# A change to a kernel

A Trainium2 kernel in Tile for eight cores. Each change is traced through the code before it is run; then its result is given, and at the end why.

## The inputs

From the reference program:

~~~python
kernel_name = 'mk_adaln_ffn_d2_seqx_r4_bd82c9'
~~~

The reference program's inputs, by name, type and shape, before any split over the cores:

~~~text
x: bfloat16 [64, 64, 1024]
cond_128: bfloat16 [64, 128]
fside_S_0: bfloat16 [64]
L0_cond_weight: bfloat16 [64, 16, 9]
L0_cond_c_weight: bfloat16 [64, 128]
L0_ffn_W_base: bfloat16 [1024, 1024]
L0_ffn_b_base: bfloat16 [1024]
L0_ffn_W_router: bfloat16 [8, 1024]
L0_ffn_lora_A: bfloat16 [8, 16, 1024]
L0_ffn_lora_B: bfloat16 [8, 1024, 16]
L1_cond_W0: bfloat16 [128, 128]
L1_cond_b0: bfloat16 [128]
L1_cond_W1: bfloat16 [128, 128]
L1_cond_b1: bfloat16 [128]
L1_cond_W2: bfloat16 [128, 8]
L1_cond_b2: bfloat16 [8]
L1_cond_weight: bfloat16 [8, 64, 64, 1]
L1_cond_bias_k: bfloat16 [8, 64]
L1_ffn_W_base: bfloat16 [1024, 1024]
L1_ffn_b_base: bfloat16 [1024]
L1_ffn_W_gate: bfloat16 [8, 1024]
L1_ffn_W_thr: bfloat16 [1024]
L1_ffn_b_thr: bfloat16 [1]
L1_ffn_A_w: bfloat16 [8, 16, 1024]
L1_ffn_B_w: bfloat16 [8, 1024, 16]
~~~

## The kernel

This version passes the check below.

~~~python
from concourse import mybir
import concourse.bass as bass
from contextlib import ExitStack
from concourse.libnrt import PhysicalAddress, get_dma_mask_from_physical, logical_to_physical_core_id
BF = mybir.dt.bfloat16
F32 = mybir.dt.float32
ALU = mybir.AluOpType
ACTF = mybir.ActivationFunctionType
AX = mybir.AxisListType
ALL = ("core_a", "core_b", "hbm")
P = 128
NS = 8
C = 64
L = 1024
KB = 8
XW = 1032
NA = 17
ND0 = KB * NA + L + P
CUT0 = [0, KB * NA + 2 * P, KB * NA + 5 * P, ND0]
PA = 652
PB = 640
GO = 140
BIG = 3.0e38
CHUNKS = [(q, h * 512, 512) for q in range(2) for h in range(2)] + [(2, 0, 512), (2, 512, 256), (2, 768, 256)]
CHUNKS += [(3, h * 256, 256) for h in range(4)]
def input_shard_spec():
    return {
        "x": (ALL, None, None),
        "cond_128": (ALL, None),
        "L0_ffn_W_base": (ALL, None),
        "L0_ffn_W_router": (ALL, None),
        "L0_ffn_lora_A": (ALL, None, None),
        "L0_ffn_lora_B": (None, ALL, None),
        "L1_ffn_W_base": (None, ALL),
        "L1_ffn_W_gate": (None, ALL),
        "L1_ffn_W_thr": (ALL,),
        "L1_ffn_A_w": (None, None, ALL),
        "L1_ffn_B_w": (None, ALL, None),
    }
def kernel(tc, ins, outs):
    nc = tc.nc
    out = outs[0]
    groups = [list(range(8))]
    x = ins["x"]
    with (
        tc.sbuf_pool(name="const", bufs=1) as cp,
        tc.sbuf_pool(name="small", bufs=4) as sp,
        tc.psum_pool(name="pm", bufs=6) as pm,
        tc.psum_pool(name="ph", bufs=1) as ph,
        tc.psum_pool(name="pt", bufs=1) as pt,
        ExitStack() as stack,
    ):
        w0 = [cp.tile([P, 8, b - a], BF, name=f"w0_{a}") for a, b in zip(CUT0, CUT0[1:])]
        wta = cp.tile([P, KB, PA], BF, name="wta")
        wtb = cp.tile([P, KB, PB], BF, name="wtb")
        land = [cp.tile([P, 8, n], BF, name=f"land{i}") for i, (_, _, n) in enumerate(CHUNKS)]
        nch = len(CHUNKS)
        cc = stack.enter_context(tc.collective(
            replica_groups=groups, shared_outs=[*(t[:] for t in w0 + [wta, wtb] + land)], sems=nch + 5,
        ))
        order = stack.enter_context(tc.manual_schedule())
        xx = [cp.tile([P, 2, XW], BF, name=f"xx{q}") for q in range(4)]
        xr = cp.tile([P, 4, L], BF, name="xr")
        def pad(q):
            nc.vector.memset(xx[q][:, :, 0:4], 0.0)
            nc.vector.memset(xx[q][:, :, 1026:XW], 0.0)
        pad(0)
        zero = cp.tile([P, 256], BF, name="zero")
        nc.vector.memset(zero[:], 0.0)
        junk = cp.tile([P, 1], F32, name="junk")
        nc.scalar.activation(junk[:], zero[:, 0:1], ACTF.Gelu)
        def warm(n):
            pw = ph.tile([P, 512], F32, name="h")
            for _ in range(n):
                nc.tensor.matmul(pw[:, 0:256], lhsT=zero[:, 0:P], rhs=zero[:], start=True, stop=True)
        warm(7)
        pad(1)
        ident = cp.tile([P, P], BF, name="ident")
        nc.gpsimd.memset(ident[:], 1.0)
        nc.gpsimd.affine_select(
            out=ident[:], in_=ident[:], compare_op=ALU.is_equal, fill=0.0, base=0,
            pattern=[[-1, P]], channel_multiplier=1,
        )
        ones = cp.tile([1, P], BF, name="ones")
        nc.vector.memset(ones[:], 1.0)
        kmask = cp.tile([P, 8], BF, name="kmask")
        def build_kmask():
            nc.gpsimd.memset(kmask[:], 1.0)
            nc.gpsimd.affine_select(
                out=kmask[:], in_=kmask[:], compare_op=ALU.is_ge, fill=0.0, base=0,
                pattern=[[-8, 8]], channel_multiplier=1,
            )
            nc.gpsimd.affine_select(
                out=kmask[:], in_=kmask[:], compare_op=ALU.is_ge, fill=0.0, base=7,
                pattern=[[8, 8]], channel_multiplier=-1,
            )
        def load_x(eng, q, z):
            eng.dma_start(
                out=xx[q][z:P:2, :, 4 - z:4 - z + L], in_=x[2 * q:2 * q + 2].rearrange("n c l -> c n l")
            )
        def load_r(q):
            nc.sync.dma_start(out=xr[:, q, :], in_=x[2 * q:2 * q + 2].rearrange("n c l -> (n c) l"))
        cwn = cp.tile([C, 16, 9], BF, name="cwn")
        wn0 = cp.tile([P, L], BF, name="wn0")
        an0 = cp.tile([NA, L], BF, name="an0")
        wn1 = cp.tile([P, 8, P], BF, name="wn1")
        an1 = cp.tile([P, P], BF, name="an1")
        rn1 = cp.tile([9, P], BF, name="rn1")
        bn = [cp.tile([P, 8, 16], BF, name=f"bn{i}") for i in range(2)]
        condn = cp.tile([NS, P], BF, name="condn")
        ccwn = cp.tile([C, P], BF, name="ccwn")
        fsb = cp.tile([P, C], BF, name="fsb")
        wc0 = cp.tile([P, P], BF, name="wc0")
        wc1 = cp.tile([P, P], BF, name="wc1")
        wc2 = cp.tile([P, 8], BF, name="wc2")
        bc0 = cp.tile([P, 1], BF, name="bc0")
        bc1 = cp.tile([P, 1], BF, name="bc1")
        b2b = cp.tile([P, 8], BF, name="b2b")
        wk = cp.tile([P, 4, C], BF, name="wk")
        bk = cp.tile([P, C], BF, name="bk")
        nc.vector.memset(bk[:], 0.0)
        bth = cp.tile([P, 1], BF, name="bth")
        brow = cp.tile([1, 2, L], BF, name="brow")
        bb = [cp.tile([P, L], BF, name=f"bb{i}") for i in range(2)]
        nc.sync.dma_start(out=wn0[:], in_=ins["L0_ffn_W_base"][:, :])
        nc.scalar.dma_start(out=an0[0:16, :], in_=ins["L0_ffn_lora_A"].rearrange("e r d -> (e r) d"))
        nc.sync.dma_start(out=an0[16:17, :], in_=ins["L0_ffn_W_router"][:, :])
        nc.scalar.dma_start(out=cwn[:], in_=ins["L0_cond_weight"][:, :, :])
        load_x(nc.sync, 0, 0)
        load_x(nc.scalar, 0, 1)
        load_x(nc.sync, 1, 0)
        load_x(nc.scalar, 1, 1)
        nc.sync.dma_start(out=bn[0][:], in_=ins["L0_ffn_lora_B"].rearrange("e o r -> o e r"))
        nc.gpsimd.dma_start(out=condn[:], in_=ins["cond_128"][:, :])
        nc.gpsimd.dma_start(out=ccwn[:], in_=ins["L0_cond_c_weight"][:, :])
        nc.gpsimd.dma_start(out=fsb[:], in_=ins["fside_S_0"][:].partition_broadcast(P))
        def gather(j, dst, src):
            sem = cc.sems[nch + j]
            inc = cc.remote_dma_broadcast_einops(dst[:], src, remote_sem=sem, repeat="R p f -> S p R f")
            cc.wait_inc(sem, inc, acquire=[dst[:]])
        pay0 = cp.tile([P, ND0], BF, name="pay0")
        pay1 = cp.tile([P, PA + PB], BF, name="pay1")
        nc.vector.memset(pay1[:, P + 9:GO], 0.0)
        def gather0(j):
            gather(j, w0[j], pay0[:, CUT0[j]:CUT0[j + 1]])
        def strided(t, kb):
            o = kb // 4 * 512 + 3 - kb % 4
            return t[:, o:o + 509:4]
        def shard_w0(kbs, copy):
            tw = pm.tile([P, 8, P], BF, name="mm")
            n = len(kbs)
            for j, kb in enumerate(kbs):
                nc.tensor.transpose(tw[:, j, :], strided(wn0, kb), ident[:])
            o = KB * NA + kbs[0] * P
            copy(pay0[:, o:o + n * P], tw[:, 0:n, :].rearrange("p a b -> p (a b)"))
        def shard_a0():
            ta = pt.tile([P, KB, NA + 1], BF, name="t")
            for kb in range(KB):
                nc.tensor.transpose(ta[:, kb, 0:NA], strided(an0, kb), ident[0:NA, 0:NA])
            nc.vector.tensor_copy(pay0[:, 0:KB * NA].rearrange("p (k a) -> p k a", a=NA), ta[:, :, 0:NA])
        def shard_b(i, dst):
            tb = pt.tile([P, P], BF, name="t")
            nc.tensor.transpose(tb[:], bn[i][:].rearrange("o e r -> o (e r)"), ident[:])
            nc.vector.tensor_copy(dst, tb[:])
        def shard_w1():
            tw = pm.tile([P, 8, P], BF, name="mm")
            for b in range(8):
                nc.tensor.transpose(tw[:, b, :], wn1[:, b, :], ident[:])
            for h in range(2):
                c = GO + 512 * h
                dst = pay1[:, c:c + 512].rearrange("d (p b) -> d b p", b=8)
                nc.scalar.copy(dst, tw[:, :, 64 * h:64 * h + 64])
        def shard_a1():
            ta = pt.tile([P, P + 16], BF, name="t")
            nc.tensor.transpose(ta[:, 0:P], an1[:], ident[:])
            nc.tensor.transpose(ta[:, P:P + 9], rn1[:], ident[0:9, 0:9])
            nc.vector.tensor_copy(pay1[:, 0:P + 9], ta[:, 0:P + 9])
        cwd = cp.tile([C, 10, 16, 2], BF, name="cwd")
        nc.vector.memset(cwd[:], 0.0)
        cw = cp.tile([P, 14, 16], BF, name="cw")
        nc.vector.memset(cw[:], 0.0)
        shard_w0([0, 1], nc.vector.tensor_copy)
        shard_a0()
        shard_w0([2, 3, 4], nc.scalar.copy)
        shard_w0([5, 6, 7], nc.scalar.copy)
        gather0(0)
        tct = pt.tile([P, 80], BF, name="t")
        nc.tensor.transpose(tct[:, 0:8], condn[:], ident[0:8, 0:8])
        nc.tensor.transpose(tct[:, 8:72], ccwn[:], ident[0:C, 0:C])
        ct = cp.tile([P, 72], BF, name="ct")
        nc.vector.tensor_copy(ct[:], tct[:, 0:72])
        condT, ccwT = ct[:, 0:8], ct[:, 8:72]
        for z in range(2):
            nc.vector.tensor_copy(cwd[:, 1 - z:10 - z, :, z], cwn[:].rearrange("c i k -> c k i"))
        gather0(1)
        warm(2)
        tcw = ph.tile([P, 10, 16], F32, name="h")
        for a in range(10):
            for g in range(4):
                nc.tensor.matmul(
                    tcw[32 * g:32 * g + 32, a, :], lhsT=cwd[:, a].rearrange("c i z -> c (i z)"),
                    rhs=ident[0:C, 16 * g:16 * g + 16], start=True, stop=True,
                )
        nc.vector.tensor_copy(cw[:, 2:12, :], tcw[:])
        sbc = cp.tile([P, NS * C], F32, name="sbc")
        ps = ph.tile([P, NS, C], F32, name="h")
        for n in range(NS):
            nc.tensor.matmul(ps[:, n, :], lhsT=ct[:, n:n + 1].to_broadcast([P, P]), rhs=ccwT, start=True, stop=True)
        nc.vector.tensor_tensor(
            sbc[:].rearrange("p (n c) -> p n c", c=C), ps[:], fsb[:].unsqueeze(1).to_broadcast([P, NS, C]), op=ALU.add
        )
        y0 = [cp.tile([P, KB, P], BF, name=f"y0_{q}") for q in range(4)]
        def conv(q):
            pcv = [pm.tile([P, 2, 2, C], F32, name="mm") for _ in range(4)]
            for s in range(2):
                for h in range(2):
                    for m in range(6):
                        o = 512 * h + 2 * m
                        for g in range(4):
                            r = slice(32 * g, 32 * g + 32)
                            nc.tensor.matmul(
                                pcv[g][:, s, h, :], lhsT=xx[q][r, s, o:o + 509:4],
                                rhs=cw[r, 2 * m:2 * m + 4, :].rearrange("p f c -> p (f c)"),
                                start=(m == 0), stop=(m == 5),
                            )
            bias = sbc[:, q * P:(q + 1) * P].rearrange("p (s g c) -> p s g c", s=2, g=4)
            dst = y0[q][:].rearrange("p k (s g c) -> p s k g c", s=2, g=4)
            for g in range(4):
                nc.vector.tensor_tensor(
                    dst[:, :, :, g, :], pcv[g][:].rearrange("p s h (f c) -> p s (h f) c", c=16),
                    bias[:, :, g, :].unsqueeze(2).to_broadcast([P, 2, KB, 16]), op=ALU.add,
                )
        conv(0)
        nc.gpsimd.dma_start(out=brow[:, 0, :], in_=ins["L0_ffn_b_base"][:].rearrange("(a l) -> a l", a=1))
        nc.gpsimd.dma_start(out=wc0[:], in_=ins["L1_cond_W0"][:, :])
        nc.gpsimd.dma_start(out=bc0[:], in_=ins["L1_cond_b0"][:].rearrange("(p a) -> p a", a=1))
        def gather_p2():
            shard_b(0, pay0[:, ND0 - P:ND0])
            gather0(2)
        def later_loads():
            pad(2)
            pad(3)
            load_r(0)
            load_x(nc.sync, 2, 0)
            load_x(nc.sync, 2, 1)
            nc.sync.dma_start(out=wn1[:], in_=ins["L1_ffn_W_base"].rearrange("(p b) d -> p b d", b=8))
            load_r(1)
            nc.sync.dma_start(out=an1[:], in_=ins["L1_ffn_A_w"].rearrange("e r d -> (e r) d"))
            nc.sync.dma_start(out=rn1[0:8, :], in_=ins["L1_ffn_W_gate"][:, :])
            nc.sync.dma_start(out=rn1[8:9, :], in_=ins["L1_ffn_W_thr"][:].rearrange("(a c) -> a c", a=1))
            nc.sync.dma_start(out=bn[1][:], in_=ins["L1_ffn_B_w"].rearrange("e o r -> o e r"))
            load_x(nc.sync, 3, 0)
            load_x(nc.sync, 3, 1)
            load_r(2)
            load_r(3)
            nc.gpsimd.dma_start(out=wc1[:], in_=ins["L1_cond_W1"][:, :])
            nc.gpsimd.dma_start(out=bc1[:], in_=ins["L1_cond_b1"][:].rearrange("(p a) -> p a", a=1))
            nc.gpsimd.dma_start(out=wc2[:], in_=ins["L1_cond_W2"][:, :])
            nc.gpsimd.dma_start(out=b2b[:], in_=ins["L1_cond_b2"][:].partition_broadcast(P))
            nc.gpsimd.dma_start(
                out=wk[:], in_=ins["L1_cond_weight"].rearrange("(a k) o i z -> (k o) a (i z)", k=2)
            )
            nc.gpsimd.dma_start(out=bk[0:8, :], in_=ins["L1_cond_bias_k"][:, :])
            nc.gpsimd.dma_start(out=bth[:], in_=ins["L1_ffn_b_thr"][:].partition_broadcast(P))
            nc.gpsimd.dma_start(out=brow[:, 1, :], in_=ins["L1_ffn_b_base"][:].rearrange("(a l) -> a l", a=1))
            build_kmask()
        def spread_bias(i):
            for h in range(0, L, 512):
                pb = pm.tile([P, 512], F32, name="mm")
                nc.tensor.matmul(pb[:], lhsT=ones[:], rhs=brow[:, i, h:h + 512], start=True, stop=True)
                nc.scalar.copy(bb[i][:, h:h + 512], pb[:])
        def residual(eng, q):
            eng.tensor_tensor(xr[:, q, :], xr[:, q, :], bb[0][:], op=ALU.add)
        h1 = cp.tile([P, 8], BF, name="h1")
        h2 = cp.tile([P, 8], BF, name="h2")
        wkd = cp.tile([P, 4, 2, C], BF, name="wkd")
        wkT = cp.tile([P, 8, C], BF, name="wkT")
        lg = cp.tile([P, 8, 8], F32, name="lg")
        lmx = cp.tile([P, 8], F32, name="lmx")
        lsm = cp.tile([P, 8], F32, name="lsm")
        att = cp.tile([P, 8, 8], F32, name="att")
        attb = cp.tile([P, P], BF, name="attb")
        attP = cp.tile([P, 4, 8], F32, name="attP")
        nbth = cp.tile([P, 1], F32, name="nbth")
        krep = cp.tile([P, 16, 8], BF, name="krep")
        bkn = cp.tile([P, C], BF, name="bkn")
        bkd = cp.tile([P, NS, C], BF, name="bkd")
        def hidden(w, b, src, dst):
            pz = ph.tile([P, 8], F32, name="h")
            nc.tensor.matmul(pz[:], lhsT=w[:], rhs=src, start=True, stop=True)
            nc.scalar.activation(dst[:], pz[:], ACTF.Gelu, bias=b[:])
        def att_logits():
            p3 = ph.tile([P, 8, 8], F32, name="h")
            for n in range(NS):
                nc.tensor.matmul(
                    p3[:, n, :], lhsT=h2[:, n:n + 1].to_broadcast([P, P]), rhs=wc2[:], start=True, stop=True
                )
            nc.vector.tensor_tensor(lg[:], p3[:], b2b[:].unsqueeze(1).to_broadcast([P, 8, 8]), op=ALU.add)
            nc.vector.reduce_max(lmx[:], lg[:], axis=AX.X)
            nc.vector.tensor_tensor(lg[:], lg[:], lmx[:].unsqueeze(2).to_broadcast([P, 8, 8]), op=ALU.subtract)
            nc.scalar.activation(lg[:], lg[:], ACTF.Exp)
            nc.vector.tensor_copy(wkd[:], wk[:].unsqueeze(2).to_broadcast([P, 4, 2, C]))
            nc.vector.reduce_sum(lsm[:], lg[:], axis=AX.X)
            nc.vector.reciprocal(lsm[:], lsm[:])
            nc.vector.tensor_tensor(att[:], lg[:], lsm[:].unsqueeze(2).to_broadcast([P, 8, 8]), op=ALU.mult)
            nc.vector.memset(attb[:, C:P], 0.0)
            nc.vector.tensor_copy(attb[:, 0:C], att[:].rearrange("p n k -> p (n k)"))
            av = att[:].rearrange("p (q s) k -> p q s k", s=2)
            nc.vector.tensor_copy(attP[0:C], av[0:C, :, 0, :])
            nc.vector.tensor_copy(attP[C:P], av[C:P, :, 1, :])
            nc.vector.tensor_scalar(nbth[:], bth[:], -1.0, None, op0=ALU.mult)
            nc.gpsimd.tensor_copy(krep[:], ident[:, 0:8].unsqueeze(1).to_broadcast([P, 16, 8]))
        def att_weights():
            twk = pt.tile([P, 4, 2, C], BF, name="t")
            for a in range(4):
                nc.tensor.transpose(
                    twk[:, a].rearrange("p k o -> p (k o)"), wkd[:, a].rearrange("p d i -> p (d i)"), ident[:]
                )
            nc.scalar.copy(wkT[:], twk[:].rearrange("p a k o -> p (a k) o"))
            pbk = ph.tile([P, C], F32, name="h")
            nc.tensor.matmul(
                pbk[:], lhsT=krep[:].rearrange("p n k -> p (n k)"), rhs=bk[:], start=True, stop=True
            )
            nc.scalar.copy(bkn[:], pbk[:])
            nc.gpsimd.tensor_tensor(
                bkd[:], bkn[:].unsqueeze(1).to_broadcast([P, NS, C]),
                kmask[:].unsqueeze(2).to_broadcast([P, NS, C]), op=ALU.mult,
            )
        aggb = cp.tile([P, NS * C], F32, name="aggb")
        attT = cp.tile([P, P], BF, name="attT")
        def aggb_1():
            tat = pt.tile([P, P], BF, name="t")
            nc.tensor.transpose(tat[:], attb[:], ident[:])
            nc.scalar.copy(attT[:], tat[:])
        def aggb_2():
            pab = pm.tile([P, NS * C], F32, name="mm")
            nc.tensor.matmul(pab[:], lhsT=attT[:], rhs=bkd[:].rearrange("p n o -> p (n o)"), start=True, stop=True)
            nc.scalar.copy(aggb[:], pab[:])
        prod = cp.tile([P, 4, C, 8], F32, name="prod")
        aggw = cp.tile([P, 4, C], F32, name="aggw")
        aggd = cp.tile([P, 4, 2, C], BF, name="aggd")
        def agg_prod(eng, q):
            eng.tensor_tensor(
                prod[:, q], wkT[:].rearrange("p k o -> p o k"),
                attP[:, q].unsqueeze(1).to_broadcast([P, C, 8]), op=ALU.mult,
            )
        def agg_sum(q):
            nc.vector.reduce_sum(aggw[:, q], prod[:, q], axis=AX.X)
            nc.vector.tensor_copy(aggd[0:C, q, 0, :], aggw[0:C, q])
            nc.vector.tensor_copy(aggd[C:P, q, 1, :], aggw[C:P, q])
        zf8 = cp.tile([P, 8], F32, name="zf8")
        nc.vector.memset(zf8[:], 0.0)
        def lora_a(layer, yt):
            hp = ph.tile([P, P + 16], F32, name="h")
            for kb in range(KB):
                if layer == 0:
                    o, w = hp[:, 0:P + 8].rearrange("p (e a) -> p e a", a=NA), w0[0][:, :, kb * NA:(kb + 1) * NA]
                else:
                    o, w = hp[:, 0:P + 9], wta[:, kb, 0:P + 9]
                nc.tensor.matmul(o, lhsT=yt[:, kb, :], rhs=w, start=(kb == 0), stop=(kb == KB - 1))
            return hp
        def gates(layer, hp, between=lambda: None):
            ex = sp.tile([P, 8], F32, name="ex")
            w = sp.tile([P, 8], F32, name="w")
            ws = sp.tile([P, 1], F32, name="ws")
            nmx = sp.tile([P, 1], F32, name="nmx")
            if layer == 0:
                hv = hp[:, 0:P + 8].rearrange("p (e a) -> p e a", a=NA)
                lt, hv = hv[:, :, 16], hv[:, :, 0:16]
            else:
                lt, hv = hp[:, P:P + 8], hp[:, 0:P].rearrange("p (e r) -> p e r", r=16)
            if layer == 0:
                m8 = sp.tile([P, 8], F32, name="m8")
                nc.vector.max(m8[:], lt)
                nc.vector.tensor_scalar(nmx[:], m8[:, 0:1], -1.0, None, op0=ALU.mult)
                nc.scalar.activation(ex[:], lt, ACTF.Exp, bias=nmx[:])
                nc.vector.memset(m8[:, 2:8], BIG)
                mr = sp.tile([P, 8], F32, name="mr")
                nc.vector.match_replace(mr[:], m8[:], lt, BIG)
                nc.vector.scalar_tensor_tensor(
                    w[:], mr[:], BIG, ex[:], op0=ALU.is_ge, op1=ALU.mult, accum_out=ws[:]
                )
            else:
                es = sp.tile([P, 1], F32, name="es")
                ez = sp.tile([P, 1], F32, name="ez")
                nc.scalar.activation(ez[:], hp[:, P + 8:P + 9], ACTF.Exp, bias=nbth[:], scale=-1.0)
                nc.vector.reduce_max(nmx[:], lt, axis=AX.X, negate=True)
                nc.scalar.activation(ex[:], lt, ACTF.Exp, bias=nmx[:], accum_out=es[:])
                nc.vector.tensor_scalar(ez[:], ez[:], 1.0, 8.0, op0=ALU.add, op1=ALU.mult)
                nc.vector.reciprocal(ez[:], ez[:])
                between()
                nc.vector.tensor_tensor(es[:], es[:], ez[:], op=ALU.mult)
                nc.vector.scalar_tensor_tensor(
                    w[:], ex[:], es[:], zf8[:], op0=ALU.subtract, op1=ALU.max, accum_out=ws[:]
                )
                nc.vector.scalar_tensor_tensor(ws[:], ws[:], 0.0, ws[:], op0=ALU.is_equal, op1=ALU.add)
            rs = sp.tile([P, 1], F32, name="rs")
            nc.vector.reciprocal(rs[:], ws[:])
            hw = sp.tile([P, 8, 16], BF, name="hw")
            nc.vector.scalar_tensor_tensor(
                hw[:], hv, rs[:],
                w[:].unsqueeze(2).to_broadcast([P, 8, 16]), op0=ALU.mult, op1=ALU.mult,
            )
            return hw
        class Ffn:
            def __init__(self, layer, yt, pieces, evict):
                self.layer, self.yt, self.pieces, self.evict = layer, yt, pieces, evict
                self.accs = {}
            def down(self):
                self.hp = lora_a(self.layer, self.yt)
            def gate(self, *between):
                self.hw = gates(self.layer, self.hp, *between)
            def base(self, i, lo=0, hi=KB):
                c0, n = self.pieces[i]
                if lo == 0:
                    self.accs[i] = pm.tile([P, 512], F32, name="mm")
                acc = self.accs[i][:, 0:n]
                if self.layer == 0:
                    acc = acc.rearrange("p (r o) -> p r o", o=P)
                for kb in range(lo, hi):
                    if self.layer == 0:
                        j = 0 if kb < 2 else 1 if kb < 5 else 2
                        o = KB * NA + kb * P - CUT0[j]
                        w = w0[j][:, c0 // P:(c0 + n) // P, o:o + P]
                    else:
                        w = wta[:, kb, GO + c0:GO + c0 + n] if c0 < 512 else wtb[:, kb, c0 - 512:c0 - 512 + n]
                    nc.tensor.matmul(acc, lhsT=self.yt[:, kb, :], rhs=w, start=(kb == 0), stop=False)
            def turn(self):
                ht = pt.tile([P, P], BF, name="t")
                nc.tensor.transpose(ht[:], self.hw[:].rearrange("p e r -> p (e r)"), ident[:])
                self.hT = sp.tile([P, P], BF, name="hT")
                nc.scalar.mul(self.hT[:], ht[:], 2.0)
            def finish(self, i, evicts=None):
                c0, n = self.pieces[i]
                acc = self.accs[i][:, 0:n]
                b = w0[2][:, c0 // P:(c0 + n) // P, 3 * P:4 * P] if self.layer == 0 else wtb[:, c0 // P:(c0 + n) // P, 512:PB]
                nc.tensor.matmul(
                    acc.rearrange("p (r o) -> p r o", o=P), lhsT=self.hT[:], rhs=b, start=False, stop=True
                )
                for d, m in evicts or [(0, n)]:
                    self.evict(acc[:, d:d + m], c0 + d, m)
                return acc, c0
        x1 = [cp.tile([P, L], BF, name=f"x1_{q}") for q in range(4)]
        x1b = [cp.tile([P, L], BF, name=f"x1b_{q}") for q in range(4)]
        def layer0(q):
            def evict(acc, c0, n):
                nc.vector.tensor_tensor(x1[q][:, c0:c0 + n], acc, xr[:, q, c0:c0 + n], op=ALU.add)
            return Ffn(0, y0[q], [(0, 512), (512, 512)], evict)
        def add_b1(eng, q, lo=0, hi=L):
            eng.tensor_tensor(x1b[q][:, lo:hi], x1[q][:, lo:hi], bb[1][:, lo:hi], op=ALU.add)
        def mix(q, lo=0, hi=KB, n=4):
            for k0 in range(lo, hi, n):
                pcv = pm.tile([P, 4, P], F32, name="mm")
                for b in range(n):
                    nc.tensor.matmul(
                        pcv[:, b, :], lhsT=x1[q][:, (k0 + b) * P:(k0 + b + 1) * P],
                        rhs=aggd[:, q].rearrange("p d o -> p (d o)"), start=True, stop=True,
                    )
                nc.vector.tensor_tensor(
                    y0[q][:, k0:k0 + n, :], pcv[:, 0:n, :],
                    aggb[:, q * P:(q + 1) * P].unsqueeze(1).to_broadcast([P, n, P]), op=ALU.add,
                )
        def layer1(q):
            def evict(acc, c0, n):
                for i, (cq, d0, m) in enumerate(CHUNKS):
                    if cq == q and c0 <= d0 < c0 + n:
                        nc.vector.tensor_tensor(
                            land[i][:, 0, :], acc[:, d0 - c0:d0 - c0 + m], x1b[q][:, d0:d0 + m], op=ALU.add
                        )
            pieces = [(0, 512), (512, 512)], [(0, 512), (512, 256), (768, 256)], [(c, 256) for c in range(0, L, 256)]
            return Ffn(1, y0[q], pieces[max(0, q - 1)], evict)
        f0 = [layer0(q) for q in range(4)]
        f1 = [layer1(q) for q in range(4)]
        nc.vector.memset(aggd[:], 0.0)
        def first(f, mixed=None, extra=()):
            f.base(0, 0, 6)
            if mixed is not None:
                mix(mixed)
            for e in extra:
                e()
            f.base(0, 6, 8)
        def second(f, nxt=None):
            f.base(1, 0, 2)
            f.turn()
            f.base(1, 2, 4)
            f.finish(0)
            if nxt:
                nxt.down()
                nxt.gate()
            f.base(1, 4, 8)
            f.finish(1)
        fa, fb = f0[0], f0[1]
        warm(6)
        fa.down()
        fa.base(0, 0, 2)
        fa.base(1, 0, 2)
        fa.gate()
        conv(1)
        gather_p2()
        later_loads()
        fa.base(0, 2, 5)
        fa.turn()
        fa.base(1, 2, 5)
        fb.down()
        fb.base(0, 0, 2)
        fb.base(1, 0, 2)
        fb.gate()
        spread_bias(0)
        fb.base(0, 2, 5)
        fb.turn()
        fb.base(1, 2, 5)
        residual(nc.vector, 0)
        fa.base(0, 5, 8)
        fa.finish(0)
        fa.base(1, 5, 8)
        fa.finish(1)
        conv(2)
        residual(nc.vector, 1)
        fb.base(0, 5, 8)
        fb.finish(0)
        fb.base(1, 5, 8)
        shard_w1()
        shard_a1()
        gather(3, wta, pay1[:, 0:PA])
        fb.finish(1)
        f0[2].down()
        f0[2].gate()
        hidden(wc0, bc0, condT, h1)
        f0[2].base(0, 0, 4)
        shard_b(1, pay1[:, PA + 512:PA + PB])
        gather(4, wtb, pay1[:, PA:PA + PB])
        hidden(wc1, bc1, h1[:], h2)
        residual(nc.gpsimd, 2)
        f0[2].base(0, 4, 8)
        f0[2].turn()
        f0[2].base(1, 0, 4)
        conv(3)
        att_logits()
        f0[2].finish(0)
        f0[3].down()
        f0[3].gate()
        f0[2].base(1, 4, 8)
        att_weights()
        spread_bias(1)
        for q in range(4):
            agg_prod(nc.gpsimd, q)
        f0[2].finish(1)
        f0[3].base(0, 0, 6)
        residual(nc.vector, 3)
        aggb_1()
        agg_sum(0)
        f0[3].base(0, 6, 8)
        f0[3].turn()
        f0[3].base(1, 0, 2)
        aggb_2()
        f0[3].base(1, 2, 4)
        f0[3].finish(0)
        mix(0)
        f0[3].base(1, 4, 6)
        f1[0].down()
        f1[0].gate()
        f0[3].base(1, 6, 8)
        f0[3].finish(1)
        add_b1(nc.gpsimd, 0)
        add_b1(nc.gpsimd, 1)
        agg_sum(1)
        first(f1[0], 1, [lambda: agg_sum(2)])
        second(f1[0], f1[1])
        first(f1[1], 2, [lambda: add_b1(nc.vector, 2)])
        agg_sum(3)
        second(f1[1], f1[2])
        first(f1[2], 3, [lambda: add_b1(nc.vector, 3)])
        f1[2].turn()
        f1[2].base(1, 0, 4)
        f1[2].finish(0)
        f1[3].down()
        f1[3].gate()
        f1[2].base(1, 4, 8)
        f1[2].finish(1)
        f1[2].base(2)
        f1[2].finish(2)
        f1[3].base(0)
        f1[3].turn()
        f1[3].base(1, 0, 4)
        f1[3].finish(0)
        f1[3].base(1, 4, 8)
        f1[3].finish(1)
        for i in (2, 3):
            f1[3].base(i)
            f1[3].finish(i)
        outv = out.rearrange("(R q s) c l -> q (s c) R l", q=4, s=2)
        def phys(rank, arm):
            chip = arm.logical - arm.logical % 8
            return logical_to_physical_core_id(chip + rank, arm.node_id_4, trn_type="TRN2")
        for arm in tc.SwitchCoreId([mybir.EngineType.Pool, mybir.EngineType.SP], n=256):
            me = arm.logical % 8
            root = phys(0, arm)
            if me == 0:
                cc.wait_entry_barrier(synchronizes=[land[0][:]])
                total = sum(get_dma_mask_from_physical(phys(r, arm), root).bit_count() for r in range(1, 8))
                for i, (q, c0, n) in enumerate(CHUNKS):
                    cc.wait_inc(cc.sems[i], total, acquire=[land[i][:]])
                    nc.sync.dma_start(out=outv[q, :, :, c0:c0 + n], in_=land[i][:])
            else:
                to = PhysicalAddress.from_phys(root, node_id=arm.node_id_4)
                mask = get_dma_mask_from_physical(phys(me, arm), root)
                for i in range(nch):
                    cc.remote_dma(
                        land[i][:, me, :], land[i][:, 0, :], remote_sem=cc.sems[i],
                        pid=to.pnc, routing_id=to.rid, dma_engine_mask=mask,
                    )
~~~

## The check

Each version is built for the chip and then run in the instruction-level simulator with its race detector on. The run must end, and the outputs must be finite and agree with the reference within bounds. A version can fail by a data race, a semaphore race, a deadlock, NaN or inf, wrong values, a read of memory that it has not written, or a refusal by the build. The simulator fills memory that was never written with NaN and refuses most reads of bytes that still belong to an earlier tile. Tile gives a tile its slot at its first write; tiles of one tag take their slots in the order in which the code first writes them, while other ready work may be reordered; a deadlock over slots is found when the kernel is built.

## Change 1, to the kernel above

~~~diff
--- before.py
+++ after.py
@@ -68,12 +68,12 @@
         zero = cp.tile([P, 256], BF, name="zero")
         nc.vector.memset(zero[:], 0.0)
         junk = cp.tile([P, 1], F32, name="junk")
-        nc.scalar.activation(junk[:], zero[:, 0:1], ACTF.Gelu)
+        nc.scalar.activation(junk[:], zero[:, 0:1], ACTF.Exp)
         def warm(n):
             pw = ph.tile([P, 512], F32, name="h")
             for _ in range(n):
                 nc.tensor.matmul(pw[:, 0:256], lhsT=zero[:, 0:P], rhs=zero[:], start=True, stop=True)
-        warm(7)
+        warm(10)
         pad(1)
         ident = cp.tile([P, P], BF, name="ident")
         nc.gpsimd.memset(ident[:], 1.0)
@@ -123,13 +123,12 @@
         brow = cp.tile([1, 2, L], BF, name="brow")
         bb = [cp.tile([P, L], BF, name=f"bb{i}") for i in range(2)]
         nc.sync.dma_start(out=wn0[:], in_=ins["L0_ffn_W_base"][:, :])
-        nc.scalar.dma_start(out=an0[0:16, :], in_=ins["L0_ffn_lora_A"].rearrange("e r d -> (e r) d"))
-        nc.sync.dma_start(out=an0[16:17, :], in_=ins["L0_ffn_W_router"][:, :])
         nc.scalar.dma_start(out=cwn[:], in_=ins["L0_cond_weight"][:, :, :])
-        load_x(nc.sync, 0, 0)
-        load_x(nc.scalar, 0, 1)
-        load_x(nc.sync, 1, 0)
-        load_x(nc.scalar, 1, 1)
+        nc.sync.dma_start(out=an0[0:16, :], in_=ins["L0_ffn_lora_A"].rearrange("e r d -> (e r) d"))
+        nc.gpsimd.dma_start(out=an0[16:17, :], in_=ins["L0_ffn_W_router"][:, :])
+        for q in range(2):
+            load_x(nc.sync, q, 0)
+            load_x(nc.sync, q, 1)
         nc.sync.dma_start(out=bn[0][:], in_=ins["L0_ffn_lora_B"].rearrange("e o r -> o e r"))
         nc.gpsimd.dma_start(out=condn[:], in_=ins["cond_128"][:, :])
         nc.gpsimd.dma_start(out=ccwn[:], in_=ins["L0_cond_c_weight"][:, :])
@@ -184,12 +183,6 @@
         shard_w0([2, 3, 4], nc.scalar.copy)
         shard_w0([5, 6, 7], nc.scalar.copy)
         gather0(0)
-        tct = pt.tile([P, 80], BF, name="t")
-        nc.tensor.transpose(tct[:, 0:8], condn[:], ident[0:8, 0:8])
-        nc.tensor.transpose(tct[:, 8:72], ccwn[:], ident[0:C, 0:C])
-        ct = cp.tile([P, 72], BF, name="ct")
-        nc.vector.tensor_copy(ct[:], tct[:, 0:72])
-        condT, ccwT = ct[:, 0:8], ct[:, 8:72]
         for z in range(2):
             nc.vector.tensor_copy(cwd[:, 1 - z:10 - z, :, z], cwn[:].rearrange("c i k -> c k i"))
         gather0(1)
@@ -203,6 +196,14 @@
                 )
         nc.vector.tensor_copy(cw[:, 2:12, :], tcw[:])
         sbc = cp.tile([P, NS * C], F32, name="sbc")
+        nc.vector.memset(wn1[0:1, 0, 0:1], 0.0)
+        tct = pt.tile([P, 80], BF, name="t")
+        nc.tensor.transpose(tct[:, 0:8], condn[:], ident[0:8, 0:8])
+        nc.tensor.transpose(tct[:, 8:72], ccwn[:], ident[0:C, 0:C])
+        ct = cp.tile([P, 72], BF, name="ct")
+        nc.vector.tensor_copy(ct[:], tct[:, 0:72])
+        condT, ccwT = ct[:, 0:8], ct[:, 8:72]
+        warm(1)
         ps = ph.tile([P, NS, C], F32, name="h")
         for n in range(NS):
             nc.tensor.matmul(ps[:, n, :], lhsT=ct[:, n:n + 1].to_broadcast([P, P]), rhs=ccwT, start=True, stop=True)
@@ -231,6 +232,7 @@
                     bias[:, :, g, :].unsqueeze(2).to_broadcast([P, 2, KB, 16]), op=ALU.add,
                 )
         conv(0)
+        conv(1)
         nc.gpsimd.dma_start(out=brow[:, 0, :], in_=ins["L0_ffn_b_base"][:].rearrange("(a l) -> a l", a=1))
         nc.gpsimd.dma_start(out=wc0[:], in_=ins["L1_cond_W0"][:, :])
         nc.gpsimd.dma_start(out=bc0[:], in_=ins["L1_cond_b0"][:].rearrange("(p a) -> p a", a=1))
@@ -238,21 +240,17 @@
             shard_b(0, pay0[:, ND0 - P:ND0])
             gather0(2)
         def later_loads():
-            pad(2)
-            pad(3)
-            load_r(0)
-            load_x(nc.sync, 2, 0)
-            load_x(nc.sync, 2, 1)
             nc.sync.dma_start(out=wn1[:], in_=ins["L1_ffn_W_base"].rearrange("(p b) d -> p b d", b=8))
-            load_r(1)
             nc.sync.dma_start(out=an1[:], in_=ins["L1_ffn_A_w"].rearrange("e r d -> (e r) d"))
             nc.sync.dma_start(out=rn1[0:8, :], in_=ins["L1_ffn_W_gate"][:, :])
             nc.sync.dma_start(out=rn1[8:9, :], in_=ins["L1_ffn_W_thr"][:].rearrange("(a c) -> a c", a=1))
+            pad(2)
+            load_x(nc.sync, 2, 0)
+            load_r(0)
+            load_x(nc.sync, 2, 1)
             nc.sync.dma_start(out=bn[1][:], in_=ins["L1_ffn_B_w"].rearrange("e o r -> o e r"))
-            load_x(nc.sync, 3, 0)
-            load_x(nc.sync, 3, 1)
+            load_r(1)
             load_r(2)
-            load_r(3)
             nc.gpsimd.dma_start(out=wc1[:], in_=ins["L1_cond_W1"][:, :])
             nc.gpsimd.dma_start(out=bc1[:], in_=ins["L1_cond_b1"][:].rearrange("(p a) -> p a", a=1))
             nc.gpsimd.dma_start(out=wc2[:], in_=ins["L1_cond_W2"][:, :])
@@ -286,11 +284,11 @@
         bkn = cp.tile([P, C], BF, name="bkn")
         bkd = cp.tile([P, NS, C], BF, name="bkd")
         def hidden(w, b, src, dst):
-            pz = ph.tile([P, 8], F32, name="h")
+            pz = pm.tile([P, 8], F32, name="mm")
             nc.tensor.matmul(pz[:], lhsT=w[:], rhs=src, start=True, stop=True)
             nc.scalar.activation(dst[:], pz[:], ACTF.Gelu, bias=b[:])
         def att_logits():
-            p3 = ph.tile([P, 8, 8], F32, name="h")
+            p3 = pm.tile([P, 8, 8], F32, name="mm")
             for n in range(NS):
                 nc.tensor.matmul(
                     p3[:, n, :], lhsT=h2[:, n:n + 1].to_broadcast([P, P]), rhs=wc2[:], start=True, stop=True
@@ -317,7 +315,7 @@
                     twk[:, a].rearrange("p k o -> p (k o)"), wkd[:, a].rearrange("p d i -> p (d i)"), ident[:]
                 )
             nc.scalar.copy(wkT[:], twk[:].rearrange("p a k o -> p (a k) o"))
-            pbk = ph.tile([P, C], F32, name="h")
+            pbk = pm.tile([P, C], F32, name="mm")
             nc.tensor.matmul(
                 pbk[:], lhsT=krep[:].rearrange("p n k -> p (n k)"), rhs=bk[:], start=True, stop=True
             )
@@ -492,82 +490,84 @@
         fa, fb = f0[0], f0[1]
         warm(6)
         fa.down()
+        gather_p2()
+        fa.gate()
+        later_loads()
         fa.base(0, 0, 2)
         fa.base(1, 0, 2)
-        fa.gate()
-        conv(1)
-        gather_p2()
-        later_loads()
+        fb.down()
+        fb.gate()
+        fb.base(0, 0, 2)
+        fb.base(1, 0, 2)
         fa.base(0, 2, 5)
         fa.turn()
         fa.base(1, 2, 5)
-        fb.down()
-        fb.base(0, 0, 2)
-        fb.base(1, 0, 2)
-        fb.gate()
-        spread_bias(0)
+        hidden(wc0, bc0, condT, h1)
         fb.base(0, 2, 5)
         fb.turn()
+        spread_bias(0)
+        residual(nc.vector, 0)
         fb.base(1, 2, 5)
-        residual(nc.vector, 0)
+        hidden(wc1, bc1, h1[:], h2)
         fa.base(0, 5, 8)
         fa.finish(0)
-        fa.base(1, 5, 8)
-        fa.finish(1)
-        conv(2)
-        residual(nc.vector, 1)
-        fb.base(0, 5, 8)
-        fb.finish(0)
-        fb.base(1, 5, 8)
         shard_w1()
         shard_a1()
         gather(3, wta, pay1[:, 0:PA])
+        fa.base(1, 5, 8)
+        fa.finish(1)
+        residual(nc.vector, 1)
+        att_logits()
+        fb.base(0, 5, 8)
+        fb.finish(0)
+        conv(2)
+        shard_b(1, pay1[:, PA + 512:PA + PB])
+        gather(4, wtb, pay1[:, PA:PA + PB])
+        pad(3)
+        load_x(nc.sync, 3, 0)
+        load_x(nc.sync, 3, 1)
+        load_r(3)
+        agg_prod(nc.gpsimd, 0)
+        fb.base(1, 5, 8)
         fb.finish(1)
         f0[2].down()
         f0[2].gate()
-        hidden(wc0, bc0, condT, h1)
-        f0[2].base(0, 0, 4)
-        shard_b(1, pay1[:, PA + 512:PA + PB])
-        gather(4, wtb, pay1[:, PA:PA + PB])
-        hidden(wc1, bc1, h1[:], h2)
-        residual(nc.gpsimd, 2)
-        f0[2].base(0, 4, 8)
+        att_weights()
+        residual(nc.vector, 2)
+        agg_sum(0)
+        f0[2].base(0, 0, 6)
+        aggb_1()
+        spread_bias(1)
+        f0[2].base(0, 6, 8)
         f0[2].turn()
-        f0[2].base(1, 0, 4)
+        f0[2].base(1, 0, 2)
+        aggb_2()
+        f0[2].base(1, 2, 4)
+        mix(0)
+        f0[2].finish(0)
+        f0[2].base(1, 4, 8)
+        f0[2].finish(1)
+        for q in range(1, 4):
+            agg_prod(nc.gpsimd, q)
+        add_b1(nc.gpsimd, 0)
+        add_b1(nc.gpsimd, 1)
+        f1[0].down()
+        f1[0].gate()
+        f1[0].base(0)
+        f1[0].turn()
         conv(3)
-        att_logits()
-        f0[2].finish(0)
+        agg_sum(1)
+        f1[0].base(1, 0, 4)
+        residual(nc.vector, 3)
+        f1[0].finish(0)
         f0[3].down()
         f0[3].gate()
-        f0[2].base(1, 4, 8)
-        att_weights()
-        spread_bias(1)
-        for q in range(4):
-            agg_prod(nc.gpsimd, q)
-        f0[2].finish(1)
-        f0[3].base(0, 0, 6)
-        residual(nc.vector, 3)
-        aggb_1()
-        agg_sum(0)
-        f0[3].base(0, 6, 8)
-        f0[3].turn()
-        f0[3].base(1, 0, 2)
-        aggb_2()
-        f0[3].base(1, 2, 4)
-        f0[3].finish(0)
-        mix(0)
-        f0[3].base(1, 4, 6)
-        f1[0].down()
-        f1[0].gate()
-        f0[3].base(1, 6, 8)
-        f0[3].finish(1)
-        add_b1(nc.gpsimd, 0)
-        add_b1(nc.gpsimd, 1)
-        agg_sum(1)
-        first(f1[0], 1, [lambda: agg_sum(2)])
-        second(f1[0], f1[1])
+        f1[0].base(1, 4, 8)
+        f1[0].finish(1)
+        first(f0[3], 1, [lambda: agg_sum(2)])
+        second(f0[3], f1[1])
+        agg_sum(3)
         first(f1[1], 2, [lambda: add_b1(nc.vector, 2)])
-        agg_sum(3)
         second(f1[1], f1[2])
         first(f1[2], 3, [lambda: add_b1(nc.vector, 3)])
         f1[2].turn()
~~~

### Trace

1. Hunks in diff order.
 - `junk` activation becomes `ACTF.Exp`. `warm(7)` becomes `warm(10)`, on `ph` tag "h".
 - First loads: `an0[0:16]` moves to sync and `an0[16:17]` to gpsimd. The x loads for q = 0, 1 all go on sync.
 - The `tct`/`ct` block (`pt` tag "t") moves behind the `cw` copy. A one-element memset of `wn1` and a `warm(1)` come with it.
 - `conv(1)` follows `conv(0)` directly (`pm` tag "mm").
 - `later_loads` is reordered. `pad(3)`, `load_x(…, 3, …)` and `load_r(3)` leave it.
 - `pz`, `p3` and `pbk` move from `ph` "h" to `pm` "mm".
 - The main sequence is reordered from `fa.down()` to `first(f1[1], …)`: gates, `hidden`, `att_logits`, `att_weights`, `agg_prod`, `agg_sum`, `mix`, `conv(2)`, `conv(3)` and the gathers.

2. `junk` and the warm counts. `nc.scalar.activation(junk[:], zero[:, 0:1], ACTF.Exp)` reads `zero`, which is memset on the line above, and nothing reads `junk`. The warm matmuls each use `start=True` into `pw[:, 0:256]`, 1024 bytes, inside one bank. Three more of them change no value.

3. First loads. Could a row of `an0` be missing? Rows 0:16 come from sync and row 16 from gpsimd, 17 rows in all, which is what `strided(an0, kb)` with `ident[0:NA, 0:NA]` reads. The x loads write partitions `z:P:2`, columns 4..1027 for z = 0 and 3..1026 for z = 1. `pad(0)` and `pad(1)` are written in the code before them, so data lands over the zeros; Tile tracks that write-after-write overlap.

4. The moved `tct` block. Does anything read `ct` before its new place? `condT` is first used in `hidden(wc0, bc0, condT, h1)`, and `ct`/`ccwT` in the `ps` loop; both stand below the copy. The `pt` slot is free once the `shard_a0` copy has read `ta`. On "h" the order is `tcw` (read by the copy into `cw`), the tile of `warm(1)`, then `ps`; each earlier tile has all its accessors in front of the next first write. No cycle arises.

5. The memset `wn1[0:1, 0, 0:1]`. Does a zero survive into the weights? `later_loads` issues the full `wn1[:]` DMA after it, and `shard_w1` comes later still. The element is overwritten, so the memset only holds that load back.

6. `conv(0)` followed by `conv(1)`. Eight "mm" tiles are wanted with six slots. Tiles 3 and 4 of `conv(1)` wait for `conv(0)` evictions, which are vector adds already written in the code and needing only `sbc` and finished matmuls. `y0[1]` is complete before `fb.down()`.

7. The "mm" count in the middle. `fa.base(0,0,2)`, `fa.base(1,0,2)` and the same two for `fb` hold 4 slots. `hidden` adds a fifth, freed by its Gelu; `spread_bias(0)` uses the remaining slots in turn, freed by scalar copies. After `fa.finish(0)` and `fa.finish(1)` two remain; `shard_w1` and `p3` take one each for a time. At `conv(2)` fb's piece 1 is live, 1 + 4 = 5. Later at `conv(3)` `f1[0]` piece 0 is live, 1 + 4 = 5, and `f1[0].base(1, 0, 4)` takes the sixth. No demand exceeds six without a drain that is already in the code.

8. "h" after the reorder: `fa.down`, `fa.gate`, `fb.down`, `fb.gate`, `f0[2]`, `f1[0]`, `f0[3]`, `f1[1]` and so on; each gate stands before the next `down`, so one slot is enough. In the `small` pool at most two `hT` or `hw` tiles are live against four slots.

9. Residuals. Is `bb[0]` written before `residual(nc.vector, 0)`? `spread_bias(0)` is the line above it, and `brow[:, 0, :]` was loaded after the convs. `load_r(0)`, `load_r(1)` and `load_r(2)` are in `later_loads`; `load_r(3)` comes before `residual(nc.vector, 3)`. Each residual precedes the `finish` that reads its `xr[:, q]`. This place is sound.

10. The attention chain, writers against readers. `att_logits()` reads `h2` (from the second `hidden`), `wc2`, `b2b`, `wk`, `bth` and `ident`, all written or loaded earlier. It writes `wkd`, `attb`, `attP`, `nbth` and `krep`. It does not write `wkT`.

11. `agg_prod`, first call. The new order runs `gather(4, …)`, `pad(3)`, the q = 3 loads, `load_r(3)`, then `agg_prod(nc.gpsimd, 0)`, then `fb.base(1, 5, 8)`, `fb.finish(1)`, `f0[2].down()`, `f0[2].gate()`, and only then `att_weights()`. The body with q = 0 is `eng.tensor_tensor(prod[:, q], wkT[:].rearrange("p k o -> p o k"), attP[:, q]…)`. Who writes `wkT` before that? The only writer in the kernel is `nc.scalar.copy(wkT[:], twk[:]…)` inside `att_weights`. The removed lines include the old call of it, and the added lines hold one call, after `f0[2].gate()`. In the old order `att_weights()` preceded the loop over all four `agg_prod` calls.

12. Could the schedule repair this? Dependencies are tracked from accesses in the order traced. At the `agg_prod(0)` trace point `wkT` has no earlier write, so no read-after-write edge exists; the later scalar copy instead becomes a write after that read. Thus every legal schedule has gpsimd reading all 8 × 64 bf16 values per partition of `wkT` before any write. `wkT` has no memset, and it is a `bufs=1` tile of its own tag, whose slot comes only at its first write. The read meets memory never written, or a tile that has no slot yet.

13. Consequence if such a read went on. `prod[:, 0]` would hold NaN, `agg_sum(0)` would carry it into `aggd`, and `mix(0)` into `y0[0]`. These come after the read itself. The calls for q = 1, 2, 3 stand after `att_weights()` and are sound.

14. Remaining places. `aggb_1` needs `attb`, and `aggb_2` needs `attT` and `bkd`, all written earlier. `mix(0)` needs `x1[0]` from `fa.finish(0)` and `fa.finish(1)`. `add_b1(0)` and `add_b1(1)` follow `spread_bias(1)` and both fb finishes. `mix(1)`, `mix(2)` and `mix(3)` follow `agg_sum(1)`, `agg_sum(2)` and `agg_sum(3)`. Gathers keep indices 0 to 4 and their semaphores.

15. Weighing. Banks, slots and semaphores close. The read of `wkT` by `agg_prod(nc.gpsimd, 0)` ahead of its only writer is certain on every schedule and is met before any NaN can reach an output. The forecast is a failure as a read of memory that was never written.

Verdict before the run: it reads memory that it has not written, or goes out of bounds (chance of passing: 2 in 100).

### Result

The version read memory that it had not written, or went out of bounds.

~~~text
concourse.bass_interp.WorkerFailure: Worker process crashed during simulation: 1 (exit code 1), 2 (exit code 1), 3 (exit code 1), 4 (exit code 1), 5 (exit code 1), 6 (exit code 1), 7 (exit code 1), 8 (exit code 1)
Worker 1 raised RuntimeError: Attempt to read data for sbuf tensor wkT_515 (id: 68) accessed memory that's uninitialized
(The other workers' errors are in this exception's `raised`, and on stderr.)
~~~

## Trying a fix

Steps 11 and 12 found this fault. The message's `wkT_515`, reported by worker 1, is the tile of step 11's `agg_prod(nc.gpsimd, 0)`. The repair must put that call after `att_weights()` and before `agg_sum(0)`; moving `att_weights()` up instead would disturb more.

~~~diff
--- before.py
+++ after.py
@@ -528,5 +528,4 @@
         load_x(nc.sync, 3, 1)
         load_r(3)
-        agg_prod(nc.gpsimd, 0)
         fb.base(1, 5, 8)
         fb.finish(1)
@@ -534,4 +533,5 @@
         f0[2].gate()
         att_weights()
+        agg_prod(nc.gpsimd, 0)
         residual(nc.vector, 2)
         agg_sum(0)
~~~

The copy into `wkT` now precedes every product, and `agg_sum(0)` still follows the product for q = 0. The move allocates no PSUM tile, so at most six "mm" tiles stay live, and `prod` is allocated once. The remaining risk is a fault of the large reordering that the stopped run hid, such as a race in the gathers. The recount of writers, slots and semaphores finds none, so a pass is likely. Chance of passing: 88 in 100.

The patched version passed the check.

The pass confirms that `agg_prod(nc.gpsimd, 0)` behind `att_weights()` cures the fault and that it hid no second one the check finds; the patched version was not run on a chip. The moved call now gets the read-after-write edge that it needs. The patch gives up only the early place of the q = 0 product. Calling `att_weights()` ahead of the old place is another mend, at the price of moving work of several engines.

## Why change 1 failed

Tile derives dependencies from accesses in the order in which the code makes them, so a read traced ahead of the sole writer gets no edge that makes it wait for that writer. Before the change, `att_weights()` stood in front of the loop over all four products.

A chip would be harmed (not run): `prod[:, 0]` would be computed from stale SBUF bytes and reach `y0[0]` through `agg_sum(0)` and `mix(0)`.

The trace in hindsight. Steps 11 and 12 decided it.

Step 2 places the memset of `zero` on the line above the activation. The line that makes `junk` stands between them; the memset still precedes the read.

Step 7 misplaces one call. It puts `shard_w1` after `fa.finish(0)` and `fa.finish(1)`, but the new order has it between the two. There fa's piece 1 and both of fb's pieces are live, so its tile is the fourth of six. The sums for `conv(2)` and `conv(3)` hold, and so does the step's conclusion.

Step 12 left open whether the read meets memory never written or a tile without a slot; the message reports uninitialized memory, met in the simulation. The patched version keeps the slot and residual order that steps 7 to 9 closed.

To carry over. When calls of helper functions are reordered in a Tile kernel, list for each moved call the buffers it reads and find the call that writes the values it needs; a reader placed before that writer gets no dependency on it.
